# A change to a kernel

A Trainium2 kernel in raw Bass. Each change is traced through the code before it is run; then its result is given, and at the end why.

## The inputs

From the reference program:

~~~python
kernel_name = 'mk_adaln_ffn_d2_seqx_r4_e2e80c'
~~~

The reference program's inputs, by name, type and shape:

~~~text
x: float32 [32, 64, 1024]
cond_512: float32 [32, 128]
L0_cond_weights: float32 [4, 64, 64, 3]
L0_cond_biases: float32 [4, 64]
L0_cond_mod_w: float32 [4, 64, 128]
L0_cond_mod_b: float32 [4, 64]
L0_ffn_A: float32 [64, 16, 1024]
L0_ffn_B: float32 [64, 1024, 16]
L0_ffn_Wr: float32 [64, 1024]
L1_cond_weights: float32 [4, 64, 64, 3]
L1_cond_biases: float32 [4, 64]
L1_cond_mod_w: float32 [4, 64, 128]
L1_cond_mod_b: float32 [4, 64]
L1_ffn_qweight: int32 [128, 1024]
L1_ffn_scales: float32 [1024, 1]
L1_ffn_zeros: float32 [1024, 1]
L1_ffn_bias: float32 [1024]
~~~

## The kernel

This version passes the check below. Parts that the changes do not touch are left out, as marked.

~~~python
from contextlib import ExitStack
import numpy as np
import concourse.bass as bass
import concourse.mybir as mybir
F32 = mybir.dt.float32
F32R = mybir.dt.float32r
I32 = mybir.dt.int32
ALU = mybir.AluOpType
ACT = mybir.ActivationFunctionType
AX = mybir.AxisListType
class Buffers:
    pass
B, C, D = 32, 64, 1024
# ... lines 14 to 16 left out
H = D // 2
DOWN_PAIRS, R_PAIRS, E_PAIRS = 3, 4, 4
NE, RANK = 64, 16
KR = NE * RANK
GROUPS = ((0, 384), (384, 768), (768, NE + KR))
ONES, QCOLS = 2, 342
KT = D // P
# ... lines 24 to 32 left out
def program(nc, t):
    with ExitStack() as outer:
        def sem(name):
            return outer.enter_context(nc.semaphore(name))
        def tensor(stack, name, shape, dt):
            return stack.enter_context(nc.sbuf_tensor(name, shape, dt))
        conv_ps = [outer.enter_context(nc.psum_tensor(f"conv_ps{i}", [P, 512], F32)) for i in range(2)]
        fold_ps = [outer.enter_context(nc.psum_tensor(f"fold_ps{i}", [P, 512], F32)) for i in range(2)]
        prod_ps = [outer.enter_context(nc.psum_tensor(f"prod_ps{i}", [P, 512], F32)) for i in range(2)]
# ... lines 42 to 54 left out
        S = Buffers()
        S.link = sem("link")
        S.edges_clear = sem("edges_clear")
        S.edges_loaded = sem("edges_loaded")
        S.edges_copied = sem("edges_copied")
        S.ident_ready = sem("ident_ready")
        S.eps_ready = sem("eps_ready")
        S.pool_link = sem("pool_link")
        S.style_loaded, S.taps_loaded, S.cols_loaded = sem("style_loaded"), sem("taps_loaded"), sem("cols_loaded")
        S.w1_loaded, S.f3_loaded, S.w2_loaded = sem("w1_loaded"), sem("f3_loaded"), sem("w2_loaded")
        S.down_loaded, S.up_loaded, S.turn_loaded = sem("down_loaded"), sem("up_loaded"), sem("turn_loaded")
        S.down_blurred, S.up_blurred, S.turn_blurred = sem("down_blurred"), sem("up_blurred"), sem("turn_blurred")
        S.hi = {g: sem(f"hi_{g}") for g in ("w1", "f3", "f2", "turn", "w2", "down")}
        S.lo = {g: sem(f"lo_{g}") for g in ("w1", "f3", "f2", "turn", "w2", "down")}
        S.down_ready = sem("down_ready")
        S.scale3_ready = sem("scale3_ready")
        S.a_hi_ready, S.a_lo_ready = sem("a_hi_ready"), sem("a_lo_ready")
        S.style_done = sem("style_done")
        S.style_sq_ready = sem("style_sq_ready")
        S.style_tab_ready = sem("style_tab_ready")
        S.pads_ready = sem("pads_ready")
        S.squares_done = sem("squares_done")
        S.tables_ready = sem("tables_ready")
        S.inner_done = sem("inner_done")
        S.inner_ready = sem("inner_ready")
        S.root_ready = sem("root_ready")
        S.bias4_ready = sem("bias4_ready")
        S.edge_ready = sem("edge_ready")
        S.edge_done = sem("edge_done")
        S.edges_done = sem("edges_done")
        S.fold3_done = sem("fold3_done")
        S.fold_in_hi = sem("fold_in_hi")
        S.fold_in_ready = sem("fold_in_ready")
        S.fold3_ready = sem("fold3_ready")
        S.fold2_done = sem("fold2_done")
        S.fold3_hi = sem("fold3_hi")
        S.fold2_ready = sem("fold2_ready")
        S.fold2_lo = sem("fold2_lo")
        S.cond_done = sem("cond_done")
        S.cond_out = sem("cond_out")
        S.fold2_hi = sem("fold2_hi")
        S.xin_loaded0 = sem("xin_loaded0")
        S.xin_loaded1 = sem("xin_loaded1")
        S.layer1_done = sem("layer1_done")
        S.xin_hi = sem("xin_hi")
        S.xin_split = sem("xin_split")
        S.cond_ready = sem("cond_ready")
        S.layer1_scaled = sem("layer1_scaled")
        S.layer1_hi = sem("layer1_hi")
        S.layer1_ready = sem("layer1_ready")
        S.turned = sem("turned")
        S.xt_hi = sem("xt_hi")
        S.xt_ready = sem("xt_ready")
        S.x1_ready = sem("x1_ready")
        S.hidden_done = sem("hidden_done")
        S.gated = sem("gated")
        S.gated_turned = sem("gated_turned")
        S.hgt_ready = sem("hgt_ready")
        S.out_done = sem("out_done")
        S.top_max = sem("top_max")
        S.exp_ready = sem("exp_ready")
        S.hgt_hi = sem("hgt_hi")
        S.tail = sem("tail")
        S.res_loaded = sem("res_loaded")
        S.slot_loaded = [sem(f"slot_loaded{k}") for k in range(SLOTS)]
        S.rowsum_read = sem("rowsum_read")
        S.zeros_added = sem("zeros_added")
        S.biased = sem("biased")
        S.y_ready = sem("y_ready")
        S.x1_stored = sem("x1_stored")
        S.quant_loaded = sem("quant_loaded")
        S.consts_loaded = sem("consts_loaded")
        S.ident_clear = sem("ident_clear")
        S.ones_ready = sem("ones_ready")
        S.y_stored = sem("y_stored")
        S.last_stored = sem("last_stored")
        S.quant_ready = sem("quant_ready")
        S.nibble_ready = sem("nibble_ready")
        S.b_hi_ready = sem("b_hi_ready")
        S.b_lo_ready = sem("b_lo_ready")
        S.a_loaded = [sem(f"a_loaded{k}") for k in range(KT)]
        S.b_loaded = [sem(f"b_loaded{k}") for k in range(KT)]
# ... lines 137 to 155 left out
        def setup_inputs(stack, L, s):
            T = lambda n, s: tensor(stack, f"L{L}_{n}", s, F32)
# ... lines 158 to 163 left out
        def setup_kept(stack, L, s):
            T = lambda n, s: tensor(stack, f"L{L}_{n}", s, F32)
            s.cols = T("cols", [P, 2 * LAYERS])
# ... lines 167 to 169 left out
        def setup_down(stack, L, s):
            T = lambda n, s: tensor(stack, f"L{L}_{n}", s, F32)
            s.down_three = T("down_three", [P, 4, C])
            s.down_raw, s.down_sum = T("down_raw", [P, 4, C]), T("down_sum", [P, 2, C])
        def setup_up(stack, L, s):
            T = lambda n, s: tensor(stack, f"L{L}_{n}", s, F32)
# ... lines 176 to 178 left out
        def setup_turn(stack, L, s):
            T = lambda n, s: tensor(stack, f"L{L}_{n}", s, F32)
            s.turn_raw, s.turn_out, s.turn_in = T("turn_raw", [P, 11, C]), T("turn_out", [P, 8, C]), T("turn_in", [P, 8, C])
        def setup_edges(stack, L, s):
            T = lambda n, s, d=F32: tensor(stack, f"L{L}_{n}", s, d)
# ... lines 184 to 194 left out
        mod_b = lambda s, l: s.cols[:, l:l + 1]
        bias_of = lambda s, l: s.cols[:, LAYERS + l:LAYERS + l + 1]
# ... lines 197 to 215 left out
        def edge_copies(v, s, bufs):
            v.wait_ge(S.x1_ready, 2 * NPAIR + 1)
# ... lines 218 to 302 left out
        def blur_turn(pool, L, s):
# ... lines 304 to 310 left out
            for tile, (first, second) in enumerate(TURN_TILES):
                two = slice(first, second + 1, second - first) if second > first else slice(first, second - 1 if second else None, second - first)
# ... lines 313 to 363 left out
        def edge_tensor(pe, L, s, layer):
# ... lines 365 to 369 left out
            if layer == 0:
                last = products(sides(prod_ps[0], 3), (0, 1), tiles(w1_hi), tiles(w1_lo), part(s.edge_hi, 0, 3), part(s.edge_lo, 0, 3))
            elif layer == 1:
                for m in range(2):
                    last = products(sides(prod_ps[m], 2), (2 * m, 2 * m + 1), tiles(s.turn_hi), tiles(s.turn_lo), part(s.edge_hi, 1, 2), part(s.edge_lo, 1, 2))
            elif layer == 2:
                last = products(sides(prod_ps[0], 3), (0, 1), tiles(s.w2_hi), tiles(s.w2_lo), part(s.edge_hi, 2, 3), part(s.edge_lo, 2, 3))
            else:
                for side in range(2):
                    one = lambda w: (lambda i: w[3][:, side, i, :])
                    last = products(prod_ps[1][:, side * B:(side + 1) * B], (2 + side, 1 + side, side), windows(s.down_hi), windows(s.down_lo), one(s.edge_hi), one(s.edge_lo))
            last.then_inc(S.edge_done, 1)
        def edge_vector(v, L, s, step):
            V = nc.vector
            lo_half, hi_half = slice(0, C), slice(C, P)
            def wide(tab, like, rows=slice(0, P)):
# ... lines 386 to 401 left out
            if step == 1:
                v.wait_ge(S.edge_done, 4 * L + 1)
                link(v, V.tensor_tensor(s.scaled[:, :, :, :].rearrange("p s j b -> p (s j) b"), prod_ps[0][:, 0:6 * B].rearrange("p (j b) -> p j b", b=B),
                                        wide(scale1, 6), ALU.mult))
                for side, rows, src, dst in ((0, lo_half, slice(0, 3), slice(0, 3)), (0, hi_half, slice(0, 2), slice(1, 3)),
                                             (1, lo_half, slice(1, 3), slice(0, 2)), (1, hi_half, slice(0, 3), slice(0, 3))):
# ... lines 408 to 410 left out
            if step == 2:
                v.wait_ge(S.edge_done, 4 * L + 2)
                link(v, V.memset(s.edge[2][:, :, :, :], 0.0))
                for m in range(2):
                    four = s.scaled[:, :, 0:2, :]
                    for side in range(2):
                        last = V.tensor_tensor(four[:, side, :, :], prod_ps[m][:, side * 2 * B:(side + 1) * 2 * B].rearrange("p (j b) -> p j b", b=B), wide(scale2, 2), ALU.mult)
                    link(v, last)
                    moves = [((0, lo_half, slice(0, 2), slice(0, 3, 2)), (0, hi_half, slice(0, 1), slice(2, 3)),
                              (1, lo_half, slice(1, 2), slice(1, 2)), (1, hi_half, slice(0, 2), slice(1, 4, 2))),
                             ((0, slice(0, P), slice(0, 2), slice(1, 4, 2)), (1, slice(0, P), slice(0, 2), slice(0, 3, 2)))][m]
# ... lines 422 to 427 left out
            if step == 3:
                v.wait_ge(S.edge_done, 4 * L + 3)
                six = lambda ap: ap[:, :, :, :].rearrange("p s j b -> p (s j) b")
                link(v, V.tensor_tensor(six(s.scaled), prod_ps[0][:, 0:6 * B].rearrange("p (j b) -> p j b", b=B), wide(scale3, 6), ALU.mult))
                link(v, V.tensor_tensor(six(s.edge[3]), six(s.scaled), wide(s.bias3, 6), ALU.add))
                parts(3)
            if step == 4:
                v.wait_ge(S.edge_done, 4 * L + 4)
                link(v, V.tensor_tensor(cond_edge[:, :, :], prod_ps[1][:, 0:2 * B].rearrange("p (s b) -> p s b", s=2), wide(demod_tab[:, 3, :], 2), ALU.mult))
# ... lines 437 to 440 left out
        def conv_buffers(b):
            T = lambda n, s, d=F32R: tensor(outer, n, s, d)
# ... lines 443 to 451 left out
        def level_buffers(conv, L):
            b = Buffers()
            b.first_sample = B * L
            b.x_hi, b.x_lo, b.h_hi, b.h_lo = conv.x_hi, conv.x_lo, conv.h_hi, conv.h_lo
            b.v_hi, b.v_lo, b.r_hi, b.r_lo, b.e_hi, b.e_lo = conv.v_hi, conv.v_lo, conv.r_hi, conv.r_lo, conv.e_hi, conv.e_lo
            return b
        def act_fold_start(act, c, bufs, first=False):
# ... lines 459 to 471 left out
        def pe_fold3(pe, c, bufs, first=False):
# ... lines 473 to 486 left out
        def act_fold3(act, c, bufs, first=False):
# ... lines 488 to 501 left out
        def pe_fold2(pe, c, bufs, first=False):
            pe.wait_ge(S.fold3_ready, 2 * c + 2)
            if first:
                pe.wait_ge(S.lo["f2"], bufs.first_sample // B + 1)
            if not first or bufs.first_sample:
                pe.wait_ge(S.fold2_hi, 2 * c)
                pe.wait_ge(S.fold2_ready, c)
            for n, (tile, m, block) in enumerate(FOLD2):
                out = fold_ps[1][:, block * P:(block + 2) * P]
                for i, (w, r) in enumerate(((fold2_hi, bufs.r_hi), (fold2_hi, bufs.r_lo), (fold2_lo, bufs.r_hi))):
                    last = nc.tensor.matmul(out, windows(w)(tile), r[:, m:R_PAIRS:2, :, :], start=(n == 0 and i == 0),
                                            stop=(n == len(FOLD2) - 1 and i == 2), skip_group_check=True)
            last.then_inc(S.fold2_done, 1)
        def act_fold2(act, c, bufs, first=False):
            act.wait_ge(S.fold2_done, c + 1)
            if not first or bufs.first_sample:
                act.wait_ge(S.cond_done, 2 * c)
            flat = lambda ap: ap.rearrange("p q a m -> p (q a) m")
            blocks = fold_ps[1][:, :].rearrange("p (q o) -> p q o", o=C)
            hi = bufs.e_hi
            nc.scalar.activation(flat(hi[:, :, :, 0:C]), blocks, ACT.Identity).then_inc(S.fold2_hi, 1)
            act.wait_ge(S.fold2_hi, 2 * c + 1)
            nc.scalar.activation(flat(hi[0:C, :, :, C:P]), flat(hi[C:P, :, :, 0:C]).bitcast(F32), ACT.Identity)
            nc.scalar.activation(flat(hi[C:P, 0:E_PAIRS - 1, :, C:P]), flat(hi[0:C, 1:E_PAIRS, :, 0:C]).bitcast(F32), ACT.Identity).then_inc(S.fold2_hi, 1)
        def dve_fold2(v, c, bufs):
            flat = lambda ap: ap.rearrange("p q a m -> p (q a) m")
            blocks = fold_ps[1][:, :].rearrange("p (q o) -> p q o", o=C)
            v.wait_ge(S.fold2_hi, 2 * c + 1)
            lo = bufs.e_lo
            low(flat(lo[:, :, :, 0:C]), blocks, flat(bufs.e_hi[:, :, :, 0:C])).then_inc(S.fold2_lo, 1)
            v.wait_ge(S.fold2_lo, c + 1)
            nc.vector.tensor_copy(flat(lo[0:C, :, :, C:P]), flat(lo[C:P, :, :, 0:C]).bitcast(F32))
            nc.vector.tensor_copy(flat(lo[C:P, 0:E_PAIRS - 1, :, C:P]), flat(lo[0:C, 1:E_PAIRS, :, 0:C]).bitcast(F32)).then_inc(S.fold2_ready, 1)
        def act_split(act, c, a, bufs, first=False):
# ... lines 536 to 542 left out
        def dve_split(v, c, a, bufs, first=False):
# ... lines 544 to 551 left out
        def pe_layer1(pe, c, a, bufs, first=False):
# ... lines 553 to 556 left out
                pe.wait_ge(S.cond_out, 2 * c + a - 1)
            cut = lambda w: (lambda i: w[a][:, i:i + H])
            products(conv_ps[a][:, :], (0, 1), tiles(w1_hi), tiles(w1_lo), cut(bufs.x_hi), cut(bufs.x_lo)).then_inc(S.layer1_done, 1)
        def act_layer1(act, c, a, bufs):
            act.wait_ge(S.layer1_done, 2 * c + a + 1)
            act.nop(nofuse=True)
            ps, hi = conv_ps[a], bufs.h_hi[a]
            nc.scalar.activation(ps[:, :], ps[:, :], ACT.Identity, bias=at(bias1, c, a, bufs), scale=at(scale1, c, a, bufs)).then_inc(S.layer1_scaled, 1)
            act.wait_ge(S.layer1_scaled, 2 * c + a + 1)
            nc.scalar.activation(hi[0:C, 1:H + 1], ps[0:C, :], ACT.Identity)
            nc.scalar.activation(hi[C:P, 2:H + 2], ps[C:P, :], ACT.Identity).then_inc(S.layer1_hi, 1)
        def dve_layer1(v, c, a, bufs):
            v.wait_ge(S.layer1_hi, 2 * c + a + 1)
            low(bufs.h_lo[a][0:C, 1:H + 1], conv_ps[a][0:C, :], bufs.h_hi[a][0:C, 1:H + 1])
            low(bufs.h_lo[a][C:P, 2:H + 2], conv_ps[a][C:P, :], bufs.h_hi[a][C:P, 2:H + 2]).then_inc(S.layer1_ready, 1)
        def pe_cond(pe, c, a, bufs):
            if a == 0:
                pe.wait_ge(S.fold2_hi, 2 * c + 2)
                pe.wait_ge(S.fold2_ready, c + 1)
            pe.wait_ge(S.layer1_ready, 2 * c + a + 1)
            cut = lambda w: (lambda q: w[a][:, q:q + H])
            products(conv_ps[a][:, :], (3, 2, 1, 0), tiles(bufs.e_hi[:, :, a, :]), tiles(bufs.e_lo[:, :, a, :]), cut(bufs.h_hi), cut(bufs.h_lo)).then_inc(S.cond_done, 1)
        def act_cond(act, c, a, bufs):
            act.wait_ge(S.cond_done, 2 * c + a + 1)
            act.nop(nofuse=True)
            nc.scalar.activation(bufs.cond[:, a, 1:H - 1], conv_ps[a][:, 1:H - 1], ACT.Identity, bias=at(bias4, c, a, bufs),
                                 scale=at(demod_tab[:, LAYERS - 1, :], c, a, bufs)).then_inc(S.cond_out, 1)
        def act_ends(act, c, a, bufs):
            n = 2 * c + a - bufs.first_sample
            ends = cond_edge[:, :, n:n + 1] if isinstance(n, int) else cond_edge[:, :, bass.ds(n, 1)]
            nc.scalar.activation(bufs.cond[:, a, 0:H:H - 1], ends.rearrange("p s u -> p (s u)"), ACT.Identity).then_inc(S.cond_ready, 1)
        def dve_pads(v, bufs):
            for a in range(2):
                for w in (bufs.h_hi[a], bufs.h_lo[a]):
                    nc.vector.memset(w[0:C, 0:1].bitcast(F32), 0.0)
                    nc.vector.memset(w[0:C, H + 1:H + 3].bitcast(F32), 0.0)
                    nc.vector.memset(w[C:P, 0:2].bitcast(F32), 0.0)
                    nc.vector.memset(w[C:P, H + 2:H + 3].bitcast(F32), 0.0)
            for w in (bufs.e_hi, bufs.e_lo):
                nc.vector.memset(w[C:P, E_PAIRS - 1, :, C:P].bitcast(F32), 0.0)
        def pe_turn(pe, f, bufs, packed):
            for a in range(2):
                pe.wait_ge(S.cond_ready, 2 * f + a + 1)
                for j in range(4):
                    cols = slice(j, H, 4) if packed else slice(j * P, (j + 1) * P)
                    last = nc.tensor.transpose(turn_ps[a][:, j * P:(j + 1) * P], bufs.cond[:, a, cols], ident[:, :])
                last.then_inc(S.turned, 1)
        def act_turn(act, f, bufs):
            for a in range(2):
                act.wait_ge(S.turned, 2 * f + a + 1)
                nc.scalar.activation(bufs.xt_hi[:, :, a * C:(a + 1) * C], turn_ps[a][:, :].rearrange("p (k o) -> p k o", k=KT),
                                     ACT.Identity).then_inc(S.xt_hi, 1)
        def dve_turn(v, f, bufs):
            for a in range(2):
                v.wait_ge(S.xt_hi, 2 * f + a + 1)
# ... lines 612 to 626 stand in the diff
            last.then_inc(S.hidden_done, 1)
        def pe_gated_turn(pe, f, bufs):
            for n in range(2):
                pe.wait_ge(S.gated, 3 * f + n + 2)
# ... lines 631 to 642 stand in the diff
            last.then_inc(S.out_done, 1)
        def act_exp(act, f, bufs):
            act.wait_ge(S.top_max, f + 1)
            nc.scalar.activation(bufs.gate_exp[:, :], bufs.scores[:, :], ACT.Exp, bias=bufs.neg_max[:, 0:1]).then_inc(S.exp_ready, 1)
        def act_gated_turn(act, f, bufs):
            for n in range(2):
                act.wait_ge(S.gated_turned, 2 * f + n + 1)
                nc.scalar.activation(bufs.xt_hi[:, 4 * n:4 * n + 4, :], turn_ps[n][:, :].rearrange("p (k o) -> p k o", k=4),
                                     ACT.Identity).then_inc(S.hgt_hi, 1)
        TOP_STEPS = 9
        def dve_route(v, f, bufs):
            V = nc.vector
            n = [0]
            def step(ins):
                n[0] += 1
                ins.then_inc(S.tail, 1)
                v.wait_ge(S.tail, TOP_STEPS * f + n[0])
                v.nop(nofuse=True)
            v.wait_ge(S.hidden_done, 3 * f + 1)
            step(V.tensor_copy(bufs.scores[:, :], hidden_ps[0][:, 0:NE]))
            step(V.max(bufs.top[:, 0:8], bufs.scores[:, :]))
            V.tensor_scalar(bufs.neg_max[:, :], bufs.top[:, 0:1], -1.0, None, ALU.mult).then_inc(S.top_max, 1)
            step(V.match_replace(bufs.rest[:, :], bufs.top[:, 0:8], bufs.scores[:, :], LOWEST))
            step(V.max(bufs.top[:, 8:16], bufs.rest[:, :]))
            step(V.match_replace(bufs.rest2[:, :], bufs.top[:, 8:16], bufs.rest[:, :], LOWEST))
            step(V.tensor_tensor(bufs.chosen[:, :], bufs.rest2[:, :], bufs.scores[:, :], ALU.is_lt))
            v.wait_ge(S.exp_ready, f + 1)
            step(V.tensor_tensor(bufs.gate[:, :], bufs.gate_exp[:, :], bufs.chosen[:, :], ALU.mult))
            step(V.tensor_reduce(bufs.norm[:, 0:1], bufs.gate[:, :], AX.X, ALU.add))
            step(V.reciprocal(bufs.norm[:, 1:2], bufs.norm[:, 0:1]))
            V.tensor_scalar(bufs.norm[:, 2:3], bufs.norm[:, 1:2], LORA_SCALE, None, ALU.mult)
        def dve_gate(v, f, n, bufs):
            v.wait_ge(S.hidden_done, 3 * f + n + 1)
            by_rank = lambda ap: ap.rearrange("p (r k) -> p r k", k=NE)
            first, end = max(GROUPS[n][0], NE), GROUPS[n][1]
            shift = GROUPS[n][0]
            nc.vector.tensor_tensor(by_rank(bufs.gated[:, first - NE:end - NE]), by_rank(hidden_ps[n][:, first - shift:end - shift]),
                                    bufs.gate[:, :].unsqueeze(1).broadcast_to([P, (end - first) // NE, NE]), ALU.mult).then_inc(S.gated, 1)
        def dve_gated_turn(v, f, bufs):
            for n in range(2):
                v.wait_ge(S.hgt_hi, 2 * f + n + 1)
                low(bufs.xt_lo[:, 4 * n:4 * n + 4, :], turn_ps[n][:, :].rearrange("p (k o) -> p k o", k=4),
                    bufs.xt_hi[:, 4 * n:4 * n + 4, :]).then_inc(S.hgt_ready, 1)
        def dve_first_residual(v, f, bufs):
            v.wait_ge(S.res_loaded, 16 * (f + 1))
            for n in range(2):
                cols = slice(n * 512, (n + 1) * 512)
                v.wait_ge(S.out_done, 2 * f + n + 1)
                nc.vector.scalar_tensor_tensor(out=bufs.res[:, cols], in0=prod_ps[n][:, :], scalar=bufs.norm[:, 2:3], in1=bufs.res[:, cols],
                                               op0=ALU.mult, op1=ALU.add).then_inc(S.x1_ready, 1)
        def evicted(f, n=0):
            return 2 * NPAIR + 3 * (f - NPAIR) + n + 1
        def pe_quant(pe, f, n, bufs, apart=False):
            if n == 0:
                pe.wait_ge(S.xt_ready, 2 * f + 2)
            if n == 0 or apart:
                pe.wait_ge(S.x1_ready, evicted(f - 1, n + 1) if apart else evicted(f))
            cols = slice(n * QCOLS, (n + 1) * QCOLS)
            out = (conv_ps[0] if apart and n == 2 else hidden_ps[n])[:, 0:QCOLS]
            for k in range(KT):
                nc.tensor.matmul(out, bufs.xt_hi[:, k, :], bufs.quant[:, k, cols], start=(k == 0), stop=False)
                last = nc.tensor.matmul(out, bufs.xt_lo[:, k, :], bufs.quant[:, k, cols], start=False, stop=(k == KT - 1))
            last.then_inc(S.out_done, 1)
        def dve_second_residual(v, f, bufs, apart=False, last=False):
            g = f - NPAIR
            thirds = [slice(max(n * QCOLS, ONES) - ONES, (n + 1) * QCOLS - ONES) for n in range(3)]
            v.wait_ge(S.biased, g + 1)
            v.wait_ge(S.out_done, evicted(f))
            nc.vector.tensor_scalar(bufs.neg_sum[:, :], hidden_ps[0][:, 0:1], -1.0, None, ALU.mult).then_inc(S.rowsum_read, 1)
            for n, cols in enumerate(thirds):
                ps = conv_ps[0] if apart and n == 2 else hidden_ps[n]
                if n:
                    v.wait_ge(S.out_done, evicted(f, n))
                nc.vector.tensor_tensor(bufs.scaled[:, cols], ps[:, QCOLS - (cols.stop - cols.start):QCOLS], bufs.scales[:, cols], ALU.mult).then_inc(S.x1_ready, 1)
# ... lines 717 to 722 left out
                if last:
                    v.wait_ge(S.x1_ready, evicted(f, n + 1))
                    nc.vector.tensor_tensor(bufs.res[:, cols], bufs.res[:, cols], bufs.scaled[:, cols], ALU.add).then_inc(S.y_ready, 1)
            if not last:
                v.wait_ge(S.zeros_added, g + 1)
                v.wait_ge(S.x1_ready, evicted(f, 3))
                nc.vector.tensor_tensor(bufs.res[:, :], bufs.res[:, :], bufs.scaled[:, :], ALU.add).then_inc(S.y_ready, 1)
        set0, set1 = Buffers(), Buffers()
        conv = Buffers()
        conv_buffers(conv)
        level0 = ExitStack()
        buf0 = level_buffers(conv, 0)
        T0 = lambda n, s, d=F32: tensor(level0, n, s, d)
        buf0.a_hi = T0("a_hi", [P, KT, NE + KR], F32R)
        with ExitStack() as stage:
            a_raw = tensor(stage, "a_raw", [P, KT, NE + KR], F32)
        buf0.a_lo = T0("a_lo", [P, KT, NE + KR], F32R)
        buf0.scores, buf0.rest, buf0.rest2 = T0("scores", [P, NE]), T0("rest", [P, NE]), T0("rest2", [P, NE])
        buf0.chosen = buf0.rest
        buf0.gate_exp, buf0.gate, buf0.top = T0("gate_exp", [P, NE]), T0("gate", [P, NE]), T0("top", [P, 2 * 8])
        buf0.neg_max, buf0.norm = T0("neg_max", [P, 1]), T0("norm", [P, 3])
        buf0.cond = T0("cond0", [P, 2, H])
# ... lines 745 to 748 left out
        buf0.b_hi = T0("b_hi", [P, KT, D], F32R)
# ... lines 750 to 754 left out
        with ExitStack() as stage:
            b_raw = tensor(stage, "b_raw", [P, KT, D], F32)
        buf0.b_lo = T0("b_lo", [P, KT, D], F32R)
        buf0.xt, buf0.res = T0("xt0", [P, KT, 2, P], F32R), T0("res0", [P, D])
        buf0.xt_hi, buf0.xt_lo = buf0.xt[:, :, 0, :], buf0.xt[:, :, 1, :]
        setup_inputs(level0, 1, set1)
        setup_kept(level0, 1, set1)
        buf0.gated = buf0.cond[:, :, :].rearrange("p a h -> p (a h)")
# ... lines 763 to 765 left out
        buf1 = [level_buffers(conv, 1) for _ in range(SLOTS)]
# ... lines 767 to 773 left out
        quant = T1("quant", [P, KT, ONES + D], F32R)
        buf1[0].cond = T1("cond10", [P, 2, H])
        scales, zeros, bias = T1("scales", [P, D]), T1("zeros", [P, D]), T1("bias", [P, D])
        for n, b in enumerate(buf1):
# ... lines 778 to 781 left out
            b.xt_hi, b.xt_lo = T1(f"xt_hi1{n}", [P, KT, P], F32R), T1(f"xt_lo1{n}", [P, KT, P], F32R)
# ... lines 783 to 787 left out
        def act_a(act, first, end):
            act_chunks(act, first, end, S.a_loaded, a_raw, buf0.a_hi, S.a_hi_ready)
        def act_b(act, first, end):
            act_chunks(act, first, end, S.b_loaded, b_raw, buf0.b_hi, S.b_hi_ready)
        def dve_a(v, first, end):
            for k in range(first, end):
                v.wait_ge(S.a_hi_ready, k + 1)
                low(buf0.a_lo[:, k, :], a_raw[:, k, :], buf0.a_hi[:, k, :]).then_inc(S.a_lo_ready, 1)
        def dve_b(v, first, end):
            for k in range(first, end):
                v.wait_ge(S.b_hi_ready, k + 1)
                low(buf0.b_lo[:, k, :], b_raw[:, k, :], buf0.b_hi[:, k, :]).then_inc(S.b_lo_ready, 1)
# ... lines 800 to 817 left out
        def _(sp):
            first_loads(sp, 0, set0)
            sp.dma_start(set0.cols[:, :], t["L0_cols"]).then_inc(S.cols_loaded, 16)
# ... lines 821 to 824 left out
            for k in range(KT):
# ... lines 826 to 833 left out
            for k in range(KT):
# ... lines 835 to 837 left out
            sp.dma_start(set1.cols[:, :], t["L1_cols"]).then_inc(S.cols_loaded, 16)
# ... lines 839 to 849 left out
            sp.wait_ge(S.hidden_done, 3 * NPAIR)
# ... lines 851 to 855 left out
            edge_loads(sp, set1, slice(0, B - 2))
# ... lines 857 to 865 left out
            for n in range(3):
                cols = slice(max(n * QCOLS, ONES) - ONES, (n + 1) * QCOLS - ONES)
                sp.wait_ge(S.y_ready, NPAIR + n)
                sp.dma_start(out_pairs[NPAIR - 1][:, cols], buf1[(END - 1) % SLOTS].res[:, cols]).then_inc(S.last_stored, 16)
            sp.wait_ge(S.last_stored, 48)
        @block.gpsimd
        def _(pool):
# ... lines 873 to 885 left out
            def next_residual(i):
                pool.wait_ge(S.x1_ready, 2 * i + 3)
# ... lines 888 to 898 left out
            pool.wait_ge(S.hidden_done, 3 * NPAIR)
# ... lines 900 to 903 left out
                blurred_lo(pool, 1, set1, group)
            pool.wait_ge(S.x1_ready, 2 * NPAIR + 1)
            pool.dma_start(x_scratch[NPAIR - 1], buf0.res[:, :]).then_inc(S.x1_stored, 16)
            pool.wait_ge(S.x1_stored, 16 * NPAIR)
            pool.wait_ge(S.edges_copied, 1)
            def load_residual(f, slot):
                pool.dma_start(buf1[slot].res[:, :], x_scratch[f - NPAIR]).then_inc(S.slot_loaded[slot], 16)
            def add_bias(slot, loads):
                b = buf1[slot]
                pool.wait_ge(S.slot_loaded[slot], 16 * loads)
                nc.gpsimd.tensor_tensor(b.res[:, :], b.res[:, :], b.bias[:, :], ALU.add).then_inc(S.biased, 1)
            def store_output(f, slot):
                pool.wait_ge(S.y_ready, f - NPAIR + 1)
                pool.dma_start(out_pairs[f - NPAIR], buf1[slot].res[:, :]).then_inc(S.y_stored, 16)
            for f in range(FIRST, FIRST + SLOTS):
                load_residual(f, f % SLOTS)
            pool.wait_ge(S.consts_loaded, 16 * 3)
            pool.wait_ge(S.edges_done, 2)
            add_bias(FIRST % SLOTS, 1)
            with pool.Fori(0, (END - FIRST - 1 - AHEAD) // SLOTS) as n:
                for j in range(SLOTS):
                    f = SLOTS * n + (FIRST + j)
                    slot = (FIRST + j) % SLOTS
                    add_bias((slot + 1) % SLOTS, n + (1 if j + 1 < SLOTS else 2))
                    store_output(f, slot)
                    pool.wait_ge(S.y_stored, 16 * (f - NPAIR) + 16)
                    load_residual(f + SLOTS, slot)
            for f in range(END - 1 - AHEAD, END - 1):
                add_bias((f + 1) % SLOTS, (f + 1 - FIRST) // SLOTS + 1)
                store_output(f, f % SLOTS)
                if f + SLOTS < END:
                    pool.wait_ge(S.y_stored, 16 * (f - NPAIR) + 16)
                    load_residual(f + SLOTS, f % SLOTS)
            pool.wait_ge(S.y_stored, 16 * (NPAIR - 1))
        @block.tensor
        def _(pe):
            style_tensor(pe, 0, set0)
            squares_tensor(pe, 0, set0)
            for a in range(2):
                pe_layer1(pe, 0, a, buf0, True)
            edge_tensor(pe, 0, set0, 0)
            pe_fold3(pe, 0, buf0, True)
            inner_tensor(pe, 0, set0, 0)
            edge_tensor(pe, 0, set0, 1)
            pe_fold2(pe, 0, buf0, True)
            inner_tensor(pe, 0, set0, 1)
            edge_tensor(pe, 0, set0, 2)
            pe_cond(pe, 0, 0, buf0)
            edge_tensor(pe, 0, set0, 3)
            pe_cond(pe, 0, 1, buf0)
            pe.wait_ge(S.ident_ready, 1)
            def first_step(i, first, conv=buf0):
                c = i + 1
                second = conv is not buf0
                pe_layer1(pe, c, 0, conv, second)
# ... lines 959 to 966 stand in the diff
                pe_gated_turn(pe, i, buf0)
# ... lines 968 to 978 stand in the diff
            f = NPAIR - 2
            first_step(f, False)
            style_tensor(pe, 1, set1)
            for n in (1, 2):
                pe_hidden(pe, f, n, buf0)
            first_products(f)
            squares_tensor(pe, 1, set1)
            for n in range(2):
                pe_adapter_out(pe, f, buf0, n)
            slot = lambda f: buf1[f % SLOTS]
            f, c = NPAIR - 1, NPAIR
            first_step(f, False, slot(c))
            inner_tensor(pe, 1, set1, 0)
            for n in (1, 2):
                pe_hidden(pe, f, n, buf0)
            inner_tensor(pe, 1, set1, 1)
            first_products(f, conv=slot(c))
            pe.wait_ge(S.bias4_ready, 2)
            pe_fold3(pe, c + 1, slot(c + 1))
            pe_adapter_out(pe, f, buf0, 0)
            pe_fold2(pe, c + 1, slot(c + 1))
            pe_layer1(pe, c + 1, 0, slot(c + 1))
            pe_adapter_out(pe, f, buf0, 1)
            c = NPAIR + 1
            pe_layer1(pe, c, 1, slot(c))
            pe_fold3(pe, c + 1, slot(c + 1))
            pe_cond(pe, c, 0, slot(c))
            pe_cond(pe, c, 1, slot(c))
            pe.wait_ge(S.x1_ready, 2 * NPAIR + 1)
            edge_tensor(pe, 1, set1, 0)
            c = NPAIR + 2
            pe_fold2(pe, c, slot(c))
            pe_layer1(pe, c, 0, slot(c))
            edge_tensor(pe, 1, set1, 1)
            pe_layer1(pe, c, 1, slot(c))
            pe_fold3(pe, c + 1, slot(c + 1))
            for a in range(2):
                pe_cond(pe, c, a, slot(c))
            i, c = NPAIR, NPAIR + AHEAD
            pe_fold2(pe, c, slot(c))
            pe_layer1(pe, c, 0, slot(c))
            edge_tensor(pe, 1, set1, 2)
            pe_layer1(pe, c, 1, slot(c))
            edge_tensor(pe, 1, set1, 3)
            pe_cond(pe, c, 0, slot(c))
            pe_turn(pe, i, slot(i), True)
            pe_cond(pe, c, 1, slot(c))
            pe.wait_ge(S.quant_ready, KT)
            pe.wait_ge(S.ones_ready, 1)
            for n in range(3):
                pe_quant(pe, i, n, slot(i))
            def second_step(i, bufs, after=None):
                c = i + AHEAD
                pe_layer1(pe, c, 0, bufs)
                pe.wait_ge(S.x1_ready, evicted(i))
# ... lines 1034 to 1037 left out
                pe_fold2(pe, c, bufs)
# ... lines 1039 to 1041 left out
                if after:
                    pe.wait_ge(S.x1_ready, evicted(i, 3))
# ... lines 1044 to 1059 left out
            pe_turn(pe, f + 2, slot(f + 2), True)
            pe_quant(pe, f + 1, 1, slot(f + 1), True)
            pe_quant(pe, f + 1, 2, slot(f + 1), True)
            for n in range(3):
                pe_quant(pe, f + 2, n, slot(f + 2), True)
        @block.scalar
        def _(act):
            def edge_tiles(L, s):
                act.wait_ge(S.turn_blurred, L + 1)
                tile_hi(L, s, "turn")
                act.wait_ge(S.w2_loaded, 16 * (L + 1))
                tile_hi(L, s, "w2")
                tile_hi(L, s, "down")
            def ready(L):
                act.wait_ge(S.bias4_ready, L + 1)
                act.wait_ge(S.edges_done, L + 1)
            def split(c, bufs, first=False):
                for a in range(2):
                    act_split(act, c, a, bufs, first)
            nc.scalar.preload_act_table(ACT.Sqrt)
            act.wait_ge(S.w1_loaded, 16)
            tile_hi(0, set0, "w1")
            act.wait_ge(S.pads_ready, 1)
            split(0, buf0, True)
            act.wait_ge(S.f3_loaded, 16)
            tile_hi(0, set0, "f3")
            act_root(act, 0, set0)
            act_down(act, 0, set0)
            act.wait_ge(S.up_blurred, 1)
            tile_hi(0, set0, "f2")
            act_fold_start(act, 0, buf0, True)
            edge_tiles(0, set0)
            act.wait_ge(S.tables_ready, 1)
            act_layer1(act, 0, 0, buf0)
            act_fold3(act, 0, buf0, True)
            act_layer1(act, 0, 1, buf0)
            act_a(act, 0, 1)
            act_fold2(act, 0, buf0, True)
            split(1, buf0)
            act_a(act, 1, 5)
            ready(0)
            act_cond(act, 0, 0, buf0)
            act_ends(act, 0, 0, buf0)
            act_a(act, 5, 7)
            act_cond(act, 0, 1, buf0)
            act_ends(act, 0, 1, buf0)
            nc.scalar.preload_act_table(ACT.Exp)
            def first_step(i, first, conv=buf0):
                c = i + 1
                second = conv is not buf0
                act_turn(act, i, buf0)
                if first:
                    act_a(act, 7, KT)
                act_layer1(act, c, 0, conv)
                act_fold3(act, c, conv, second)
                act_layer1(act, c, 1, conv)
                if first:
                    act_b(act, 0, 3)
                act_exp(act, i, buf0)
                act_fold2(act, c, conv)
                if first:
                    act_b(act, 3, KT)
            def first_pair(i, first=False):
                c = i + 1
                act_fold_start(act, c, buf0)
                first_step(i, first)
                act_gated_turn(act, i, buf0)
                for a in range(2):
                    act_cond(act, c, a, buf0)
                    act_ends(act, c, a, buf0)
                split(c + 1, buf0)
            first_pair(0, True)
            with act.Fori(1, NPAIR - 2) as i:
                first_pair(i)
            f, c = NPAIR - 2, NPAIR - 1
            act_fold_start(act, c, buf0)
            first_step(f, False)
            act.wait_ge(S.w1_loaded, 32)
            tile_hi(1, set1, "w1")
            act.wait_ge(S.f3_loaded, 32)
            tile_hi(1, set1, "f3")
            act_gated_turn(act, f, buf0)
            for a in range(2):
                act_cond(act, c, a, buf0)
                act_ends(act, c, a, buf0)
            split(NPAIR, buf1[NPAIR % SLOTS], True)
            act_root(act, 1, set1)
            act_down(act, 1, set1)
            act.wait_ge(S.up_blurred, 2)
            tile_hi(1, set1, "f2")
            nc.scalar.preload_act_table(ACT.Exp)
            slot = lambda f: buf1[f % SLOTS]
            f, c = NPAIR - 1, NPAIR
            act_fold_start(act, c, slot(c), True)
            act.wait_ge(S.tables_ready, 2)
            first_step(f, False, slot(c))
            act_fold_start(act, c + 1, slot(c + 1))
            act_gated_turn(act, f, buf0)
            act.wait_ge(S.bias4_ready, 2)
            for a in range(2):
                act_cond(act, c, a, slot(c))
            c = NPAIR + 1
            split(c, slot(c))
            act_fold3(act, c, slot(c))
            edge_tiles(1, set1)
            act_nibbles(act, 0, 4)
            act_fold2(act, c, slot(c))
            act_fold_start(act, c + 1, slot(c + 1))
            act_layer1(act, c, 0, slot(c))
            act_nibbles(act, 4, 6)
            act_layer1(act, c, 1, slot(c))
            act_fold3(act, c + 1, slot(c + 1))
            split(c + 1, slot(c + 1))
            act_cond(act, c, 0, slot(c))
            act.wait_ge(S.edges_copied, 1)
            act_nibbles(act, 6, KT)
            act_cond(act, c, 1, slot(c))
            c = NPAIR + 2
            act_fold_start(act, c + 1, slot(c + 1))
            act_fold2(act, c, slot(c))
# ... lines 1180 to 1186 left out
            act_fold2(act, c, slot(c))
# ... lines 1188 to 1200 left out
            def second_step(i, bufs, last=False):
                c = i + AHEAD
                act_turn(act, i, bufs)
                act_layer1(act, c, 0, bufs)
                act_fold3(act, c, bufs)
                act_layer1(act, c, 1, bufs)
                act_fold2(act, c, bufs)
                if not last:
                    split(c + 1, bufs)
                    act_fold_start(act, c + 1, bufs)
                for a in range(2):
                    act_cond(act, c, a, bufs)
                    act_ends(act, c, a, bufs)
                    if last and a == 0:
                        act_turn(act, i + 1, slot(i + 1))
            loops = (END - FIRST - 1 - AHEAD) // SLOTS
            with act.Fori(0, loops - 1) as n:
                for j in range(SLOTS):
                    second_step(SLOTS * n + (FIRST + 1 + j), buf1[(FIRST + 1 + j) % SLOTS])
            for j in range(SLOTS):
                f = FIRST + 1 + SLOTS * (loops - 1) + j
                second_step(f, slot(f), last=(j == SLOTS - 1))
            for f in range(END - AHEAD + 1, END):
                act_turn(act, f, slot(f))
        @block.vector
        def _(v):
            v.sem_inc(S.x1_ready, 1)
            v.sem_inc(S.rowsum_read, 1)
            for a in range(2):
                nc.vector.memset(x_in[a][0:C, H:H + 1], 0.0)
                pads = nc.vector.memset(x_in[a][C:P, 0:1], 0.0)
            pads.then_inc(S.pads_ready, 1)
            def split(c, bufs, first=False):
                for a in range(2):
                    dve_split(v, c, a, bufs, first)
            dve_pads(v, conv)
            sums_vector(v, 0, set0)
            style_vector(v, 0, set0)
            raw_lo(v, 0, set0, "w1")
            split(0, buf0, True)
            raw_lo(v, 0, set0, "f3")
            edge_vector(v, 0, set0, 0)
            tables_vector(v, 0, set0)
            dve_fold_start(v, 0, buf0)
            edge_vector(v, 0, set0, 1)
            dve_fold3(v, 0, buf0)
            inner_vector(v, 0, set0, 0)
            raw_lo(v, 0, set0, "w2")
            dve_layer1(v, 0, 0, buf0)
            edge_vector(v, 0, set0, 2)
            inner_vector(v, 0, set0, 1)
            dve_layer1(v, 0, 1, buf0)
            dve_fold2(v, 0, buf0)
            edge_vector(v, 0, set0, 3)
            split(1, buf0)
            edge_vector(v, 0, set0, 4)
            dve_a(v, 0, 4)
# ... lines 1258 to 1274 stand in the diff
                first_step(i, first)
                first_gates(i, first)
# ... lines 1277 to 1284 stand in the diff
            with v.Fori(1, NPAIR - 2) as i:
                first_pair(i)
            slot = lambda f: buf1[f % SLOTS]
            f, c = NPAIR - 2, NPAIR - 1
            dve_fold_start(v, c, buf0)
            first_step(f)
            sums_vector(v, 1, set1)
            first_gates(f)
            for n in (1, 2):
                dve_gate(v, f, n, buf0)
            style_vector(v, 1, set1)
            raw_lo(v, 1, set1, "w1")
            raw_lo(v, 1, set1, "f3")
            dve_gated_turn(v, f, buf0)
            split(NPAIR, slot(NPAIR), True)
            tables_vector(v, 1, set1)
            dve_fold_start(v, NPAIR, slot(NPAIR))
            dve_first_residual(v, f, buf0)
            f, c = NPAIR - 1, NPAIR
            first_step(f, conv=slot(c))
            first_gates(f, conv=slot(c))
            inner_vector(v, 1, set1, 0)
            dve_fold_start(v, c + 1, slot(c + 1))
            for n in (1, 2):
                dve_gate(v, f, n, buf0)
            inner_vector(v, 1, set1, 1)
            dve_gated_turn(v, f, buf0)
            c = NPAIR + 1
            split(c, slot(c))
            dve_fold3(v, c, slot(c))
            v.wait_ge(S.quant_loaded, 16)
            v.wait_ge(S.turn_blurred, 2)
            nc.vector.memset(quant[:, :, 0:ONES].bitcast(F32), 1.0).then_inc(S.ones_ready, 1)
            dve_nibbles(v, 0, 4)
            v.wait_ge(S.res_loaded, 16 * NPAIR)
            dve_fold2(v, c, slot(c))
            dve_fold_start(v, c + 1, slot(c + 1))
            dve_nibbles(v, 4, 5)
            dve_layer1(v, c, 0, slot(c))
            dve_nibbles(v, 5, 6)
            dve_first_residual(v, f, buf0)
            edge_copies(v, set1, buf0)
            dve_layer1(v, c, 1, slot(c))
            edge_vector(v, 1, set1, 0)
            dve_nibbles(v, 6, KT)
            c = NPAIR + 2
            dve_fold3(v, c, slot(c))
            split(c, slot(c))
            edge_vector(v, 1, set1, 1)
            dve_fold_start(v, c + 1, slot(c + 1))
            raw_lo(v, 1, set1, "w2")
            dve_fold2(v, c, slot(c))
            for a in range(2):
                dve_layer1(v, c, a, slot(c))
            c = NPAIR + AHEAD
# ... lines 1340 to 1342 left out
            dve_fold2(v, c, slot(c))
# ... lines 1344 to 1353 left out
            def second_step(i, bufs, last=False):
# ... lines 1355 to 1359 left out
                dve_fold2(v, c, bufs)
# ... lines 1361 to 1383 left out
def level_arrays(cond, w, biases, mod_w, mod_b):
# ... lines 1385 to 1387 left out
    cols = np.concatenate([twice(mod_b).T, twice(biases).T], axis=1)
# ... lines 1389 to 1392 left out
    return {
        "head": head, "cols": cols, "taps": w.transpose(2, 0, 1, 3),
# ... lines 1395 to 1400 left out
def lay_out(inputs):
# ... lines 1402 to 1411 left out
    rows = lambda m: m.reshape(m.shape[0], KT // 2, P, 2).transpose(2, 1, 3, 0).reshape(P, KT, m.shape[0])
    out["adapter_in"] = np.concatenate([rows(a["L0_ffn_Wr"]), rows(a["L0_ffn_A"].transpose(1, 0, 2).reshape(KR, D))], axis=2)
    b = polyphase(a["L0_ffn_B"].transpose(0, 2, 1))
    out["adapter_out"] = b.reshape(NE, KT, 2, D).transpose(2, 0, 1, 3).reshape(P, KT, D)
# ... lines 1416 to 1433 left out
~~~

## The check

Each version is built for the chip and then run in the instruction-level simulator with its race detector on. The run must end, and the outputs must be finite and agree with the reference within bounds. A version can fail by a data race, a semaphore race, a deadlock, NaN or inf, wrong values, a read of memory that it has not written, or a refusal by the build. The simulator fills memory that was never written with NaN and refuses most reads of bytes that still belong to an earlier tile.

## Change 1, to the kernel above

~~~diff
--- before.py
+++ after.py
@@ -612,15 +612,32 @@
                 low(bufs.xt_lo[:, :, a * C:(a + 1) * C], turn_ps[a][:, :].rearrange("p (k o) -> p k o", k=KT),
                     bufs.xt_hi[:, :, a * C:(a + 1) * C]).then_inc(S.xt_ready, 1)
         hidden_ps = (prod_ps[0], prod_ps[1], turn_ps[1])
-        def pe_hidden(pe, f, n, bufs, first=False):
+        def pe_hidden_hi(pe, f, n, bufs):
             if n == 0:
                 pe.wait_ge(S.xt_ready, 2 * f + 2)
                 pe.wait_ge(S.x1_ready, 2 * f + 1)
             cols = slice(*GROUPS[n])
             out = hidden_ps[n][:, 0:cols.stop - cols.start]
             for k in range(KT):
-                if first and n == 0:
+                if n == 0:
+                    pe.wait_ge(S.a_hi_ready, k + 1)
+                for w in (bufs.xt_hi, bufs.xt_lo):
+                    nc.tensor.matmul(out, w[:, k, :], bufs.a_hi[:, k, cols], start=(k == 0 and w is bufs.xt_hi), stop=False)
+        def pe_hidden_lo(pe, f, n, bufs):
+            cols = slice(*GROUPS[n])
+            out = hidden_ps[n][:, 0:cols.stop - cols.start]
+            for k in range(KT):
+                if n == 0:
                     pe.wait_ge(S.a_lo_ready, k + 1)
+                last = nc.tensor.matmul(out, bufs.xt_hi[:, k, :], bufs.a_lo[:, k, cols], start=False, stop=(k == KT - 1))
+            last.then_inc(S.hidden_done, 1)
+        def pe_hidden(pe, f, n, bufs):
+            if n == 0:
+                pe.wait_ge(S.xt_ready, 2 * f + 2)
+                pe.wait_ge(S.x1_ready, 2 * f + 1)
+            cols = slice(*GROUPS[n])
+            out = hidden_ps[n][:, 0:cols.stop - cols.start]
+            for k in range(KT):
                 nc.tensor.matmul(out, bufs.xt_hi[:, k, :], bufs.a_hi[:, k, cols], start=(k == 0), stop=False)
                 nc.tensor.matmul(out, bufs.xt_hi[:, k, :], bufs.a_lo[:, k, cols], start=False, stop=False)
                 last = nc.tensor.matmul(out, bufs.xt_lo[:, k, :], bufs.a_hi[:, k, cols], start=False, stop=(k == KT - 1))
@@ -631,12 +648,25 @@
                 for j in range(4):
                     last = nc.tensor.transpose(turn_ps[n][:, j * P:(j + 1) * P], bufs.gated[:, n * 512 + j * P:n * 512 + (j + 1) * P], ident[:, :])
                 last.then_inc(S.gated_turned, 1)
-        def pe_adapter_out(pe, f, bufs, n, first=False):
+        def pe_adapter_out_hi(pe, f, bufs, n):
             pe.wait_ge(S.hgt_ready, 2 * f + 2)
             cols = slice(n * 512, (n + 1) * 512)
             for k in range(KT):
-                if first and n == 0:
+                if n == 0:
+                    pe.wait_ge(S.b_hi_ready, k + 1)
+                for w in (bufs.xt_hi, bufs.xt_lo):
+                    nc.tensor.matmul(prod_ps[n][:, :], w[:, k, :], bufs.b_hi[:, k, cols], start=(k == 0 and w is bufs.xt_hi), stop=False)
+        def pe_adapter_out_lo(pe, f, bufs, n):
+            cols = slice(n * 512, (n + 1) * 512)
+            for k in range(KT):
+                if n == 0:
                     pe.wait_ge(S.b_lo_ready, k + 1)
+                last = nc.tensor.matmul(prod_ps[n][:, :], bufs.xt_hi[:, k, :], bufs.b_lo[:, k, cols], start=False, stop=(k == KT - 1))
+            last.then_inc(S.out_done, 1)
+        def pe_adapter_out(pe, f, bufs, n):
+            pe.wait_ge(S.hgt_ready, 2 * f + 2)
+            cols = slice(n * 512, (n + 1) * 512)
+            for k in range(KT):
                 nc.tensor.matmul(prod_ps[n][:, :], bufs.xt_hi[:, k, :], bufs.b_hi[:, k, cols], start=(k == 0), stop=False)
                 nc.tensor.matmul(prod_ps[n][:, :], bufs.xt_hi[:, k, :], bufs.b_lo[:, k, cols], start=False, stop=False)
                 last = nc.tensor.matmul(prod_ps[n][:, :], bufs.xt_lo[:, k, :], bufs.b_hi[:, k, cols], start=False, stop=(k == KT - 1))
@@ -959,8 +989,16 @@
                 pe_turn(pe, i, buf0, False)
                 pe_layer1(pe, c, 1, conv)
                 pe_fold3(pe, c, conv, second)
-                pe_hidden(pe, i, 0, buf0, first)
-                pe_fold2(pe, c, conv, second)
+                if first:
+                    for n in range(3):
+                        pe_hidden_hi(pe, i, n, buf0)
+                        if n == 1:
+                            pe_fold2(pe, c, conv)
+                    for n in range(3):
+                        pe_hidden_lo(pe, i, n, buf0)
+                else:
+                    pe_hidden(pe, i, 0, buf0)
+                    pe_fold2(pe, c, conv, second)
             def first_products(i, first=False, conv=buf0):
                 c = i + 1
                 pe_cond(pe, c, 0, conv)
@@ -968,11 +1006,18 @@
                 pe_cond(pe, c, 1, conv)
             def first_pair(i, first):
                 first_step(i, first)
-                for n in (1, 2):
-                    pe_hidden(pe, i, n, buf0)
+                if not first:
+                    for n in (1, 2):
+                        pe_hidden(pe, i, n, buf0)
                 first_products(i)
-                for n in range(2):
-                    pe_adapter_out(pe, i, buf0, n, first)
+                if first:
+                    for n in range(2):
+                        pe_adapter_out_hi(pe, i, buf0, n)
+                    for n in range(2):
+                        pe_adapter_out_lo(pe, i, buf0, n)
+                else:
+                    for n in range(2):
+                        pe_adapter_out(pe, i, buf0, n)
             first_pair(0, True)
             with pe.Fori(1, NPAIR - 2) as i:
                 first_pair(i, False)
@@ -1258,17 +1303,18 @@
             def first_step(i, first=False, conv=buf0):
                 c = i + 1
                 dve_turn(v, i, buf0)
-                if first:
-                    dve_a(v, 4, KT)
                 dve_layer1(v, c, 0, conv)
                 dve_fold3(v, c, conv)
                 dve_layer1(v, c, 1, conv)
+                if first:
+                    dve_a(v, 4, KT)
             def first_gates(i, first=False, conv=buf0):
+                if first:
+                    dve_fold2(v, i + 1, conv)
                 dve_route(v, i, buf0)
                 dve_gate(v, i, 0, buf0)
-                dve_fold2(v, i + 1, conv)
-                if first:
-                    dve_b(v, 0, 4)
+                if not first:
+                    dve_fold2(v, i + 1, conv)
             def first_pair(i, first=False):
                 c = i + 1
                 dve_fold_start(v, c, buf0)
@@ -1277,8 +1323,10 @@
                 for n in (1, 2):
                     dve_gate(v, i, n, buf0)
                 if first:
-                    dve_b(v, 4, KT)
+                    dve_b(v, 0, 1)
                 dve_gated_turn(v, i, buf0)
+                if first:
+                    dve_b(v, 1, KT)
                 split(c + 1, buf0)
                 dve_first_residual(v, i, buf0)
             first_pair(0, True)
~~~

### Trace

1. The hunks, in order.
- PE, hidden products: `pe_hidden_hi` (xt_hi and xt_lo against a_hi, waits on `S.a_hi_ready`) and `pe_hidden_lo` (xt_hi against a_lo, waits on `S.a_lo_ready`, increments `S.hidden_done`) are added. `pe_hidden` loses `first`. Banks are prod_ps[0], prod_ps[1], turn_ps[1].
- PE, adapter out: the same split, with `S.b_hi_ready`, `S.b_lo_ready` and `S.out_done`, in prod_ps[0] and prod_ps[1].
- PE `first_step`: the first trip runs hi 0, hi 1, `pe_fold2`, hi 2, lo 0, lo 1, lo 2.
- PE `first_pair`: the first trip drops `pe_hidden` for n = 1, 2 and uses the split adapter products.
- Vector `first_step` and `first_gates`: `dve_a(v, 4, KT)` moves behind `dve_layer1(v, c, 1, conv)`. On the first trip `dve_fold2` moves ahead of `dve_route`. `dve_b(v, 0, 4)` goes away.
- Vector `first_pair`: `dve_b(v, 0, 1)` comes before `dve_gated_turn`, `dve_b(v, 1, KT)` after it.
- The scalar block is not altered.

2. Hidden products, accumulation on the first trip (f = 0). For each n, `start=(k == 0 and w is bufs.xt_hi)` is true only on the first matmul, and the 8 lo matmuls follow with `start=False`. Each n has its own bank, and `pe_fold2`, which runs between hi 1 and hi 2, writes `fold_ps[1]`. The Trainium skill says that `first_mm` clears bits only in the bank holding the output, so no open group loses its bits. The three groups hold 8·3 = 24 products each, the same set as before in another order.

3. Hidden products, waits. `pe_hidden_hi` at n = 0 waits `S.xt_ready` ≥ 2 and `S.x1_ready` ≥ 1. `x1_ready` gets 1 from `v.sem_inc(S.x1_ready, 1)`. `xt_ready` reaches 2 after `dve_turn` has read turn_ps[1], so hi 2 may overwrite that bank. n = 1 and 2 have no wait of their own but follow n = 0 on the same queue. The a_hi waits go to 8, and lo 0 waits a_lo_ready to 8, before n = 1 and 2 read the same chunks. Coverage is complete.

4. Is a_lo_ready = 8 reachable on the vector queue before anything that needs PE's lo products? `dve_a(v, 0, 4)` runs before `first_pair`; `dve_a(v, 4, KT)` needs a_hi_ready = 8, given by `act_a(act, 7, KT)` right after `act_turn`. In front of it stand `dve_turn`, `dve_layer1(1, 0)`, `dve_fold3(1)` and `dve_layer1(1, 1)`. The last needs `S.layer1_hi` ≥ 2·1+1+1 = 4 from `act_layer1(act, c, 1, conv)`, which needs `S.layer1_done` = 4. PE issues `pe_layer1(pe, c, 1, conv)` ahead of the hidden products. The bodies of `pe_fold3` and `dve_fold3` are left out; their order relative to these is as before. No cycle shows here.

5. `pe_fold2(pe, 1, conv)` inside the first trip. Before, `second` was False here since conv is buf0, so leaving out the fourth argument changes nothing. It waits `S.fold3_ready` ≥ 4, `S.fold2_hi` ≥ 2 and `S.fold2_ready` ≥ 1; the c = 0 fold gives the last two values. `fold3_ready` depends on `dve_fold3(1)`, which now no longer has `dve_a` in front of it. So `S.fold2_done` reaches 2.

6. The moved `dve_fold2` on the vector queue. The new lines are
`if first: dve_fold2(v, i + 1, conv)` and then `dve_route(v, i, buf0)`.
With i = 0, c = 1, its first wait is `v.wait_ge(S.fold2_hi, 2 * c + 1)`, that is 3. Who brings fold2_hi to 3? The increments are the two in `act_fold2`. `act_fold2(act, 0, buf0, True)` leaves the count at 2. The third comes from the `act_fold2(act, 1, ...)` in the scalar `first_step`.

7. Where does that stand on the scalar queue? The whole function is printed and unchanged: `act_turn`, `act_a(7, KT)`, `act_layer1(c, 0)`, `act_fold3`, `act_layer1(c, 1)`, `act_b(act, 0, 3)`, `act_exp(act, i, buf0)`, then `act_fold2(act, c, conv)`. `act_exp` begins with `act.wait_ge(S.top_max, f + 1)`, which is 1 for f = 0.

8. Who raises `S.top_max` to 1? In `dve_route`: `V.tensor_scalar(bufs.neg_max[:, :], ...).then_inc(S.top_max, 1)`. That is on the vector queue, now behind `dve_fold2(v, 1, conv)`. Could the vector engine go past the unmet wait? The Trainium skill describes each engine as one instruction stream, with VectorE's and ScalarE's queues strict FIFO; the `wait_ge` stands in the vector stream before `dve_route`. Likewise scalar cannot pass `act_exp` to reach `act_fold2`.

So vector holds at fold2_hi ≥ 3 with the value 2, and scalar holds at top_max ≥ 1 with the value 0. Each needs the other. In the old order `dve_route` came first, raised top_max, and only then did `dve_fold2` wait, so the cycle is new.

9. Could a different path break it? `first_pair(0, True)` on vector calls `first_gates(i, first)`, so the branch is taken. Only `act_fold2` raises fold2_hi in the printed code, and its call for c = 1 is fixed behind `act_exp`. PE finishes its lo products (hidden_done = 3) and stops at `pe_cond`, waiting `S.fold2_hi` ≥ 2·1+2 = 4; it gives neither missing count.

10. Adapter-out split, for completeness. `pe_adapter_out_hi` waits hgt_ready ≥ 2 and b_hi_ready up to 8; `pe_adapter_out_lo` waits b_lo_ready up to 8. Vector puts `dve_b(1, KT)` after `dve_gated_turn` and before `dve_first_residual`, which needs out_done. The b_hi chunks 3 to 7 come from `act_b(act, 3, KT)`, again behind `act_fold2`. The order is sound by itself but is never reached.

11. Anything that fails sooner? a_lo reuses the bytes of the closed a_raw stage, as b_lo does with b_raw; each `low` call names its own chunk k, after a_hi of that chunk is ready. hi products read only a_hi, so they do not meet those writes. No earlier race or unwritten read stands out in the new code.

12. Weighing. The wait cycle between vector `dve_fold2(1)` and scalar `act_exp(0)` does not depend on timing: it is met on every schedule in the first pair, before any output of that pair. The forecast is that the run stops with vector, scalar and then PE waiting for ever.

Verdict before the run: it deadlocks (chance of passing: 2 in 100).

### Result

The version deadlocked.

~~~text
DeadlockException: Deadlock detected!
simulate(): machine quiescent with 10 timeline(s) still parked — deadlock:
  Core 0: DVE waits for ACT, ACT waits for DVE.
  The program has branches, so an instruction said to be still to come may never run.
  Core 0: DVE is stuck at I-4182 (TensorTensor, kernel.py:139): fold2_hi (Sem158) is 2 and must be >= 3. ACT I-3023 (Activation, kernel.py:522) would add 1, but comes 2 instructions after I-3020, where ACT is stuck; 25 more instructions would add to it.
  Core 0: ACT is stuck at I-3020 (Activation, kernel.py:676): top_max (Sem177) is 0 and must be >= 1. DVE I-4193 (TensorScalarPtr, kernel.py:694) would add 1, but comes 7 instructions after I-4182, where DVE is stuck; 3 more instructions would add to it.
  Core 0: SP is stuck at I-5309 (FusedRegOps, just before kernel.py:844): xin_split (Sem163) is 4 and must be >= 6. DVE I-4246 (TensorScalarPtr, kernel.py:550) would add 1, but comes 37 instructions after I-4182, where DVE is stuck; 23 more instructions would add to it.
  Core 0: PL is stuck at I-5319 (FusedRegOps, just before kernel.py:918): x1_ready (Sem171) is 1 and must be >= 3. DVE I-4253 (TensorScalarPtr, kernel.py:721
~~~

## Trying a fix

Steps 6 to 8 found it: DVE holds at `fold2_hi` 2 of 3, ACT at `top_max` 0 of 1; the SP and cut PL lines follow. A repair must put ACT's first-trip `act_fold2` before `act_exp`, matching the moved `dve_fold2`; restoring the vector order would undo the change.

~~~diff
--- before.py
+++ after.py
@@ -1161,8 +1161,11 @@
                 if first:
                     act_b(act, 0, 3)
-                act_exp(act, i, buf0)
-                act_fold2(act, c, conv)
                 if first:
+                    act_fold2(act, c, conv)
+                    act_exp(act, i, buf0)
                     act_b(act, 3, KT)
+                else:
+                    act_exp(act, i, buf0)
+                    act_fold2(act, c, conv)
             def first_pair(i, first=False):
                 c = i + 1
~~~

`act_fold2(1)` needs `fold2_done` at 2 and `cond_done` at 2, and neither depends on `dve_route`. `fold2_hi` then passes 3, the vector engine reaches `top_max`, and `act_exp` follows. Later trips keep their matching order. No count or buffer changes. The remaining risk is a fault in the split adapter products or the left-out loads, which the deadlock hid; the printed waits there look complete. Chance of passing: 90 in 100.

The patched version passed the check.

The patched version passes in the simulator and was not run on a chip. The patch cures the cycle and keeps every part of the change; its run tests the split hidden and adapter products only together with the other moves. "A repair must put" and "restoring the vector order would undo the change" are too strong: putting `dve_fold2` back behind `dve_gate(v, i, 0, buf0)` would also break the cycle, and would take back only that move.

## Why change 1 failed

The deciding rule is in the code: program order on each queue and the semaphore counts. Before the change `dve_route` stood ahead of `dve_fold2` on every trip, so the vector engine released `act_exp` before it waited for the fold, and the scalar order could stay as it was. The Trainium skill gives each engine its own instruction stream and lists unsatisfiable semaphore waits among the causes of hangs, so a chip would hang too; not run.

The trace in hindsight. The forecast was right, and steps 6 to 8 decided it. The failing run does not reach the adapter-out split of step 10, and the printed part of its message does not show how far PE got in the hidden products of steps 2 and 3. The patched version keeps those split products and passes, which settles them in the simulator only. Step 4 left the bodies of `pe_fold3` and `dve_fold3` open, and step 11 rested partly on left-out lines; the failing run does get past `dve_fold3`, since DVE arrives at I-4182.

To carry over. When a block with a wait is moved ahead of another on one engine's queue, find the increment that meets the wait on the other engine and list every wait standing before it there; if one is met only by the block just passed over, directly or through a third engine, the move closes a cycle unless the other queue is reordered too.
